# A change to a kernel

A Trainium2 kernel in raw Bass. Each change is traced through the code before it is run; then its result is given, and at the end why.

## The kernel

This version passes the check below.

~~~python
import concourse.bass as bass
from concourse import mybir
from contextlib import ExitStack
F32 = mybir.dt.float32
F32R = mybir.dt.float32r
ALU = mybir.AluOpType
ACT = mybir.ActivationFunctionType
P = 128
KT = 4
B = KT * P
RAW = 4
SPLIT = 5
LAG = 2
AHEAD = 2
TUNE = (1.3, 3.0, 5.0)
SLOPE = 0.01
EPS = 1e-5
LAST = 5
def sweep_blocks(NB):
    def first_sweep(i):
        upper = [(i, j, 1, None) for j in range(i + 1, NB)]
        lower = [(i, j, 1, 2) for j in range(i)]
        row = []
        while upper or lower:
            if upper:
                row.append(upper.pop(0))
            if lower and (len(lower) > 1 or not upper):
                row.append(lower.pop(0))
        return row + [(i, i, 1, 2)]
    blocks = [(i, j, 1, None) for j in range(2, NB) for i in (0, 1)]
    blocks += [(0, 1, 1, None), (0, 0, 1, 2), (1, 0, 1, 2), (1, 1, 1, 2)]
    for i in range(2, NB):
        blocks += first_sweep(i)
    for p in (2, 4):
        up = [(i, j, p, p + 1) for i in range(NB - 2, -1, -1) for j in range(NB - 1, i, -1)]
        down = [(i, j, p + 1, p + 2 if p + 2 <= LAST else None) for i in range(NB) for j in range(i + 1)]
        up.insert(0, up.pop(2))
        down.insert(0, down.pop(2))
        blocks += up + down
    return blocks
def plan(blocks, NB):
    PRODUCT, LAYER, TO_LAYER1, TO_NEXT, TO_Y = 2.6, 0.9, TUNE[0], TUNE[1], TUNE[2]
    LOAD, SPLIT_TIME = 2.8, 2.6
    need, rows, seen = {}, {}, {}
    for t, (i, j, p, q) in enumerate(blocks):
        for kind, r in (("lead", p), ("trail", q)):
            if r:
                need[(r, i)] = need.get((r, i), 0) + 1
                rows[(kind, r, i)] = rows.get((kind, r, i), 0) + 1
    known = {(0, j): 4.0 + 4.0 * ((j - 2) % NB) for j in range(NB)}
    order, jobs, waiting, splits = [], [], [], {}
    slot, ready, loaded = {}, {}, []
    groups, open_groups = {}, {"lead": [], "trail": []}
    bank_free = {"lead": [(0, None), (1, None)], "trail": [(0, None), (1, None)]}
    todo = {("lead", t) for t in range(len(blocks))} | {("trail", t) for t in range(len(blocks)) if blocks[t][3]}
    done = set()
    layer_done = [0, 0, 0]
    now = 0.0
    def take_slot(k, at):
        t = len(slot)
        if t == len(blocks):
            return
        start = max(loaded[-1] if loaded else 2.0, ready[t - RAW] + 2.0 if t >= RAW else 0.0)
        loaded.append(start + LOAD)
        ready[t] = max(loaded[-1], at, ready[t - 1] if t else 0.0) + SPLIT_TIME
        slot[t] = k
        splits.setdefault(len(order) - 1, []).append(t)
    def key_of(kind, t):
        i, _, p, q = blocks[t]
        return (kind, p if kind == "lead" else q, i)
    def when(kind, t):
        key = key_of(kind, t)
        y = (key[1] - 1, blocks[t][1])
        if t not in slot or y not in known or (kind == "trail" and ("lead", t) not in done):
            return None
        if key not in groups and not bank_free[kind]:
            return None
        if need[key[1:]] == 1 and len(jobs) > layer_done[0]:
            return None
        return max(known[y], ready[t])
    def product(kind, t):
        nonlocal now
        key = key_of(kind, t)
        if key not in groups:
            groups[key] = bank_free[kind].pop(0)
        todo.discard((kind, t))
        done.add((kind, t))
        order.append((kind, t))
        now += PRODUCT
        rows[key] -= 1
        need[key[1:]] -= 1
        if rows[key] == 0:
            bank_free[kind].append((groups[key][0], key))
            if need[key[1:]] == 0:
                jobs.append((key[1], key[2], kind, t))
                waiting.append([now + TO_LAYER1, 1, len(jobs) - 1])
        if kind == "trail" or not blocks[t][3]:
            take_slot(slot[t], now)
    for k in range(SPLIT):
        take_slot(k, 0.0)
    while todo or waiting:
        able = [w for w in waiting if w[1] == 3 or layer_done[w[1]] >= w[2]]
        able = [w for w in able if layer_done[w[1] - 1] == w[2]]
        due = [w for w in able if w[0] <= now]
        if due:
            w = min(due, key=lambda w: w[2])
            waiting.remove(w)
            now += LAYER
            order.append((f"layer{w[1]}", w[2]))
            layer_done[w[1] - 1] += 1
            if w[1] < 3:
                waiting.append([now + TO_NEXT, w[1] + 1, w[2]])
            else:
                known[jobs[w[2]][:2]] = now + TO_Y
            continue
        leads = [("lead", t) for t in range(len(blocks)) if ("lead", t) in todo and t in slot]
        trails = [("trail", t) for t in range(len(blocks)) if ("trail", t) in todo and ("lead", t) in done]
        times = {e: when(*e) for e in leads + trails}
        go_lead = [e for e in leads if times[e] is not None and times[e] <= now]
        go_trail = [e for e in trails if times[e] is not None and times[e] <= now]
        if go_trail and (not go_lead or len(trails) > LAG):
            product(*go_trail[0])
        elif go_lead:
            product(*go_lead[0])
        else:
            later = [t for t in list(times.values()) + [w[0] for w in able] if t is not None]
            now = max(now + 0.05, min(later))
    plan.time = now
    return order, jobs, splits, slot, groups
def build(nc, x, adj_blocks, weights, biases, out):
    NB = adj_blocks.shape[0]
    N = NB * B
    blocks = sweep_blocks(NB)
    order, jobs, splits, slot, groups = plan(blocks, NB)
    job_of = {(p, i): m for m, (p, i, _, _) in enumerate(jobs)}
    product_no, last_use = {}, {}
    for kind, a in order:
        if kind in ("lead", "trail"):
            product_no[(kind, a)] = len(product_no) + 1
            last_use[a] = product_no[(kind, a)]
    before_in_slot, holder = {}, {}
    for t in range(len(blocks)):
        before_in_slot[t] = holder.get(slot[t])
        holder[slot[t]] = t
    def row_of(kind, t):
        return (kind, blocks[t][2 if kind == "lead" else 3], blocks[t][0])
    first, last = {}, {}
    for e in product_no:
        first.setdefault(row_of(*e), e)
        last[row_of(*e)] = e
    job_end = {(kind, t): m for m, (_, _, kind, t) in enumerate(jobs)}
    saves = [e for e in product_no if last[row_of(*e)] == e and e not in job_end]
    assert all(kind == "trail" for kind, _ in saves)
    save_no = {e: n + 1 for n, e in enumerate(saves)}
    saved_as = {row_of(*e)[1:]: n for e, n in save_no.items()}
    with ExitStack() as ctx:
        def sbuf(name, shape, dt=F32):
            return ctx.enter_context(nc.sbuf_tensor(name, shape, dt))
        def psum(name):
            return ctx.enter_context(nc.psum_tensor(name, [P, B], F32))
        def sem(name):
            return ctx.enter_context(nc.semaphore(name))
        raw = [sbuf(f"raw{k}", [P, KT * B]) for k in range(RAW)]
        a_hi = [sbuf(f"a_hi{k}", [P, KT * B], F32R) for k in range(SPLIT)]
        a_lo = [sbuf(f"a_lo{k}", [P, KT * B], F32R) for k in range(SPLIT)]
        y_hi = [sbuf(f"y_hi{g}", [P, N], F32R) for g in range(2)]
        y_lo = [sbuf(f"y_lo{g}", [P, N], F32R) for g in range(2)]
        partial = [sbuf(f"partial{i}", [P, B]) for i in range(NB)]
        x0 = sbuf("x0", [P, B])
        h1 = sbuf("h1", [P, B])
        h2 = sbuf("h2", [P, B])
        yv = sbuf("yv", [P, B])
        w_sb = [[sbuf(f"w{s}{n}", [P, P]) for n in range(3)] for s in range(2)]
        b_sb = [[sbuf(f"b{s}{n}", [P, 1]) for n in range(2)] for s in range(2)]
        b3_sb = [sbuf(f"b3_{s}", [P, P]) for s in range(2)]
        stats = sbuf("stats", [P, KT, 6])
        moments = sbuf("moments", [P, NB * KT, 2])
        std = sbuf("std", [P, NB * KT])
        rstd = sbuf("rstd", [P, NB * KT])
        bank = {"lead": [psum(f"lead{k}") for k in range(2)],
                "trail": [psum(f"trail{k}") for k in range(2)]}
        ps1, ps2, ps3 = psum("ps1"), psum("ps2"), psum("ps3")
        weights_landed = sem("weights_landed")
        x_landed = [sem(f"x_landed{j}") for j in range(NB)]
        raw_landed = [sem(f"raw_landed{k}") for k in range(RAW)]
        hi_ready = sem("hi_ready")
        lo_ready = sem("lo_ready")
        products = sem("products")
        saved = sem("saved")
        x0_ready = sem("x0_ready")
        layer_done = [sem(f"layer{n + 1}_done") for n in range(3)]
        bias1_done = sem("bias1_done")
        bias2_done = sem("bias2_done")
        h1_ready = sem("h1_ready")
        h2_ready = sem("h2_ready")
        bias3_done = sem("bias3_done")
        relu3_done = sem("relu3_done")
        y_hi_ready = sem("y_hi_ready")
        y_ready = sem("y_ready")
        norm_step = sem("norm_step")
        var_ready = sem("var_ready")
        std_ready = sem("std_ready")
        centred = sem("centred")
        relu_ready = sem("relu_ready")
        h_ready = sem("h_ready")
        x_again = [sem(f"x_again{i}") for i in range(NB)]
        out_written = sem("out_written")
        block = ctx.enter_context(nc.Block())
        h_order = []
        for _, j, _, _ in blocks:
            if j not in h_order:
                h_order.append(j)
        wanted_by = {[b[1] for b in blocks].index(j): n for n, j in enumerate(h_order)}
        def x_rows(i):
            return x[i * B:(i + 1) * B, :].rearrange("(k p) f -> p k f", p=P)
        def tiles(buf):
            return buf[:, :].rearrange("p (k f) -> p k f", f=P)
        def final(m):
            return jobs[m][0] == LAST
        def y_at(m):
            p, i = jobs[m][:2]
            return (y_hi[p % 2][:, i * B:(i + 1) * B], y_lo[p % 2][:, i * B:(i + 1) * B])
        def splits_before(m):
            return sum(not final(k) for k in range(m))
        @block.sync
        def _(sp):
            for t, (i, j, _, _) in enumerate(blocks):
                if t < NB:
                    sp.dma_start(tiles(partial[h_order[t]]), x_rows(h_order[t])).then_inc(x_landed[h_order[t]], 16)
                if t >= RAW:
                    sp.wait_ge(lo_ready, KT * (t - RAW + 1))
                sp.dma_start(raw[t % RAW][:, :], adj_blocks[i, j, :, :]).then_inc(raw_landed[t % RAW], 16)
        @block.gpsimd
        def _(pool):
            for s in range(2):
                for n in range(3):
                    pool.dma_start(w_sb[s][n][:, :], weights[s][n]).then_inc(weights_landed, 16)
                for n in range(2):
                    pool.dma_start(b_sb[s][n][:, :], biases[s][n].rearrange("(p a) -> p a", a=1))\
                        .then_inc(weights_landed, 16)
                pool.dma_start(b3_sb[s][:, :], biases[s][2].partition_broadcast(P))\
                    .then_inc(weights_landed, 16)
            ends = [m for m in range(len(jobs)) if final(m)]
            def store(m):
                i = jobs[m][1]
                pool.wait_ge(y_ready, m + 1)
                pool.dma_start(out[i * B:(i + 1) * B, :].rearrange("(k p) f -> p k f", p=P),
                               tiles(partial[i])).then_inc(out_written, 16)
            for n, m in enumerate(ends):
                i = jobs[m][1]
                pool.wait_ge(x0_ready, m + 1)
                pool.dma_start(tiles(partial[i]), x_rows(i)).then_inc(x_again[i], 16)
                if n:
                    store(ends[n - 1])
            store(ends[-1])
            pool.wait_ge(out_written, 16 * len(ends))
        @block.scalar
        def _(act):
            def root(n):
                act.wait_ge(var_ready, n + 1)
                at = slice(n * KT, (n + 1) * KT)
                act.activation(std[:, at], std[:, at], ACT.Sqrt).then_inc(std_ready, 1)
            def relu_hi(n):
                j = h_order[n]
                act.wait_ge(centred, n + 1)
                act.activation(y_hi[0][:, j * B:(j + 1) * B], yv[:, :], ACT.Relu).then_inc(relu_ready, 1)
            def split_hi(t, k):
                n = wanted_by.get(t)
                if n is not None and k == 0:
                    if n == 0:
                        root(0)
                    relu_hi(n)
                if k == 0:
                    if before_in_slot[t] is not None:
                        act.wait_ge(products, last_use[before_in_slot[t]])
                    act.wait_ge(raw_landed[t % RAW], 16 * (t // RAW + 1))
                at = slice(k * B, (k + 1) * B)
                act.activation(a_hi[slot[t]][:, at], raw[t % RAW][:, at], ACT.Copy).then_inc(hi_ready, 1)
                if n is not None and k == 1 and n + 1 < NB:
                    root(n + 1)
            for t in splits[-1]:
                for k in range(KT):
                    split_hi(t, k)
            act.wait_ge(weights_landed, 16 * 12)
            tail = []
            for n, (kind, a) in enumerate(order):
                if kind in ("lead", "trail"):
                    for piece in tail:
                        split_hi(*piece)
                    pieces = [(t, k) for t in splits.get(n, []) for k in range(KT)]
                    now = len(pieces) if n + 1 == len(order) or order[n + 1][0] in ("lead", "trail") else AHEAD
                    for piece in pieces[:now]:
                        split_hi(*piece)
                    tail = pieces[now:]
                    continue
                m, s = a, 1 - jobs[a][0] % 2
                if kind == "layer1":
                    act.wait_ge(layer_done[0], m + 1)
                    if m >= 1:
                        act.wait_ge(layer_done[1], m)
                    act.activation(h1[:, :], ps1[:, :], ACT.Identity, bias=b_sb[s][0][:, 0:1]).then_inc(bias1_done, 1)
                elif kind == "layer2":
                    act.wait_ge(layer_done[1], m + 1)
                    if m >= 1:
                        act.wait_ge(layer_done[2], m)
                    act.activation(h2[:, :], ps2[:, :], ACT.Identity, bias=b_sb[s][1][:, 0:1]).then_inc(bias2_done, 1)
                elif not final(m):
                    act.wait_ge(relu3_done, m + 1)
                    act.activation(y_at(m)[0], yv[:, :], ACT.Copy).then_inc(y_hi_ready, 1)
        @block.vector
        def _(dve):
            step = [0]
            def own(ins):
                step[0] += 1
                ins.then_inc(norm_step, 1)
                dve.wait_ge(norm_step, step[0])
            def leaky_relu(h):
                return dve.scalar_tensor_tensor(out=h[:, :], in0=h[:, :], scalar=SLOPE, in1=h[:, :],
                                                op0=ALU.mult, op1=ALU.max)
            def variance(n):
                j = h_order[n]
                dve.wait_ge(x_landed[j], 16)
                for k in range(KT):
                    ins = dve.bn_stats(stats[:, k, :], partial[j][:, k * P:(k + 1) * P])
                own(ins)
                for k in range(KT):
                    ins = dve.bn_aggr(moments[:, n * KT + k, :], stats[:, k, :])
                own(ins)
                at = slice(n * KT, (n + 1) * KT)
                dve.tensor_scalar(std[:, at], moments[:, at, 1], EPS, None, ALU.add).then_inc(var_ready, 1)
            def normalise(n):
                j = h_order[n]
                at = slice(n * KT, (n + 1) * KT)
                dve.wait_ge(std_ready, n + 1)
                own(dve.reciprocal(rstd[:, at], std[:, at]))
                if n:
                    dve.wait_ge(h_ready, n)
                for k in range(KT):
                    c = n * KT + k
                    ins = dve.tensor_scalar(yv[:, k * P:(k + 1) * P], partial[j][:, k * P:(k + 1) * P],
                                            moments[:, c, 0:1], rstd[:, c:c + 1], ALU.subtract, ALU.mult)
                ins.then_inc(centred, 1)
            def relu_lo(n):
                at = slice(h_order[n] * B, (h_order[n] + 1) * B)
                dve.wait_ge(relu_ready, n + 1)
                dve.scalar_tensor_tensor(out=y_lo[0][:, at], in0=yv[:, :], scalar=0.0,
                                         in1=y_hi[0][:, at].bitcast(F32), op0=ALU.max, op1=ALU.subtract)\
                    .then_inc(h_ready, 1)
            def split_lo(t, k):
                n = wanted_by.get(t)
                if n is not None and k == 0:
                    if n == 0:
                        variance(0)
                    normalise(n)
                dve.wait_ge(hi_ready, KT * t + k + 1)
                at = slice(k * B, (k + 1) * B)
                dve.tensor_tensor(a_lo[slot[t]][:, at], raw[t % RAW][:, at],
                                  a_hi[slot[t]][:, at].bitcast(F32), ALU.subtract).then_inc(lo_ready, 1)
                if n is not None and k == 0:
                    relu_lo(n)
                if n is not None and k == 1 and n + 1 < NB:
                    variance(n + 1)
            for t in splits[-1]:
                for k in range(KT):
                    split_lo(t, k)
            dve.wait_ge(weights_landed, 16 * 12)
            tail = []
            for n, (kind, a) in enumerate(order):
                if kind in ("lead", "trail"):
                    t, e = a, (kind, a)
                    src = bank[kind][groups[row_of(kind, t)][0]]
                    for piece in tail:
                        split_lo(*piece)
                    if e in job_end:
                        m = job_end[e]
                        p, i = jobs[m][:2]
                        dve.wait_ge(products, product_no[e])
                        if m >= 1:
                            dve.wait_ge(layer_done[0], m)
                        if (p, i) in saved_as:
                            dve.wait_ge(saved, saved_as[(p, i)])
                            ins = dve.tensor_tensor(x0[:, :], src[:, :], partial[i][:, :], ALU.add)
                        else:
                            ins = dve.tensor_copy(x0[:, :], src[:, :])
                        ins.then_inc(x0_ready, 1)
                    elif e in save_no:
                        i = blocks[t][0]
                        dve.wait_ge(products, product_no[e])
                        dve.tensor_copy(partial[i][:, :], src[:, :]).then_inc(saved, 1)
                    pieces = [(t, k) for t in splits.get(n, []) for k in range(KT)]
                    now = len(pieces) if n + 1 == len(order) or order[n + 1][0] in ("lead", "trail") else AHEAD
                    for piece in pieces[:now]:
                        split_lo(*piece)
                    tail = pieces[now:]
                elif kind in ("layer1", "layer2"):
                    m = a
                    h, biased, ready = (h1, bias1_done, h1_ready) if kind == "layer1" else (h2, bias2_done, h2_ready)
                    dve.wait_ge(biased, m + 1)
                    leaky_relu(h).then_inc(ready, 1)
                elif kind == "layer3":
                    m = a
                    p, i = jobs[m][:2]
                    dve.wait_ge(layer_done[2], m + 1)
                    if m >= 1:
                        dve.wait_ge(y_ready, m)
                    dve.tensor_tensor(tiles(yv), tiles(ps3),
                                      b3_sb[1 - p % 2][:, :].unsqueeze(1).to_broadcast([P, KT, P]),
                                      ALU.add).then_inc(bias3_done, 1)
                    dve.wait_ge(bias3_done, m + 1)
                    leaky_relu(yv).then_inc(relu3_done, 1)
                    if final(m):
                        dve.wait_ge(relu3_done, m + 1)
                        dve.wait_ge(x_again[i], 16)
                        dve.tensor_tensor(partial[i][:, :], partial[i][:, :], yv[:, :], ALU.add)\
                            .then_inc(y_ready, 1)
                    else:
                        hi, lo = y_at(m)
                        dve.wait_ge(y_hi_ready, splits_before(m) + 1)
                        dve.tensor_tensor(lo, yv[:, :], hi.bitcast(F32), ALU.subtract).then_inc(y_ready, 1)
        @block.tensor
        def _(pe):
            pe.wait_ge(weights_landed, 16 * 12)
            for kind, a in order:
                if kind in ("lead", "trail"):
                    t, e = a, (kind, a)
                    i, j, p, q = blocks[t]
                    r = p if kind == "lead" else q
                    row = row_of(kind, t)
                    dst = bank[kind][groups[row][0]][:, :]
                    if r == 1:
                        pe.wait_ge(h_ready, h_order.index(j) + 1)
                    else:
                        pe.wait_ge(y_ready, job_of[(r - 1, j)] + 1)
                    if first[row] == e and groups[row][1]:
                        before = last[groups[row][1]]
                        if before in job_end:
                            pe.wait_ge(x0_ready, job_end[before] + 1)
                        else:
                            pe.wait_ge(saved, save_no[before])
                    for k in range(KT):
                        yk = slice((j * KT + k) * P, (j * KT + k + 1) * P)
                        ak = slice(k * B, (k + 1) * B)
                        yh, yl = y_hi[(r - 1) % 2][:, yk], y_lo[(r - 1) % 2][:, yk]
                        ah, al = a_hi[slot[t]][:, ak], a_lo[slot[t]][:, ak]
                        if kind == "lead":
                            pe.wait_ge(lo_ready, KT * t + k + 1)
                        pe.matmul(dst, yh, ah, start=(first[row] == e and k == 0), stop=False)
                        pe.matmul(dst, yh, al, start=False, stop=False)
                        ins = pe.matmul(dst, yl, ah, start=False, stop=(last[row] == e and k == KT - 1))
                    ins.then_inc(products, 1)
                    continue
                m, s = a, 1 - jobs[a][0] % 2
                w = w_sb[s][int(kind[-1]) - 1][:, :]
                if kind == "layer1":
                    pe.wait_ge(x0_ready, m + 1)
                    if m >= 1:
                        pe.wait_ge(h1_ready, m)
                    pe.matmul(ps1[:, :], w, x0[:, :], start=True, stop=True).then_inc(layer_done[0], 1)
                elif kind == "layer2":
                    pe.wait_ge(h1_ready, m + 1)
                    if m >= 1:
                        pe.wait_ge(h2_ready, m)
                    pe.matmul(ps2[:, :], w, h1[:, :], start=True, stop=True).then_inc(layer_done[1], 1)
                else:
                    pe.wait_ge(h2_ready, m + 1)
                    if m >= 1:
                        pe.wait_ge(bias3_done, m)
                    for k in range(KT):
                        ins = pe.matmul(ps3[:, k * P:(k + 1) * P], h2[:, k * P:(k + 1) * P], w,
                                        start=True, stop=True)
                    ins.then_inc(layer_done[2], 1)
def kernel(x, adj, L0_gnn_v_node_feats, L0_gnn_uv_W1, L0_gnn_uv_b1, L0_gnn_uv_W2, L0_gnn_uv_b2,
           L0_gnn_uv_W3, L0_gnn_uv_b3, L0_gnn_vu_W1, L0_gnn_vu_b1, L0_gnn_vu_W2, L0_gnn_vu_b2,
           L0_gnn_vu_W3, L0_gnn_vu_b3):
    import numpy as np
    import concourse.bacc as bacc
    from concourse.bass_utils import run_bass_kernel_spmd
    x = np.asarray(x)
    nb = x.shape[0] // B
    blocks = np.ascontiguousarray(np.asarray(adj).reshape(nb, B, nb, KT, P).transpose(0, 2, 4, 3, 1)
                                  .reshape(nb, nb, P, KT * B))
    arrays = {"x": x, "adj_blocks": blocks}
    for side, ws in (("uv", (L0_gnn_uv_W1, L0_gnn_uv_W2, L0_gnn_uv_W3)),
                     ("vu", (L0_gnn_vu_W1, L0_gnn_vu_W2, L0_gnn_vu_W3))):
        for n, w in enumerate(ws):
            arrays[f"{side}_w{n + 1}"] = np.asarray(w)
    for side, bs in (("uv", (L0_gnn_uv_b1, L0_gnn_uv_b2, L0_gnn_uv_b3)),
                     ("vu", (L0_gnn_vu_b1, L0_gnn_vu_b2, L0_gnn_vu_b3))):
        for n, b in enumerate(bs):
            arrays[f"{side}_b{n + 1}"] = np.asarray(b)
    nc = bacc.Bacc("TRN2", target_bir_lowering=False, num_devices=1)
    ap = {name: nc.dram_tensor(name, a.shape, mybir.dt.from_np(a.dtype), kind="ExternalInput").ap()
          for name, a in arrays.items()}
    out = nc.dram_tensor("out", x.shape, mybir.dt.from_np(x.dtype), kind="ExternalOutput").ap()
    build(nc, ap["x"], ap["adj_blocks"],
          [[ap[f"{side}_w{n + 1}"] for n in range(3)] for side in ("uv", "vu")],
          [[ap[f"{side}_b{n + 1}"] for n in range(3)] for side in ("uv", "vu")], out)
    return run_bass_kernel_spmd(nc, [arrays], core_ids=[0]).results[0]["out"]
~~~

## The check

Each version is built for the chip and then run in the instruction-level simulator with its race detector on. The run must end, and the outputs must be finite and agree with the reference within bounds. A version can fail by a data race, a semaphore race, a deadlock, NaN or inf, wrong values, a read of memory that it has not written, or a refusal by the build. The simulator fills memory that was never written with NaN and refuses most reads of bytes that still belong to an earlier tile.

## Change 1, to the kernel above

~~~diff
--- before.py
+++ after.py
@@ -177,6 +177,7 @@
         moments = sbuf("moments", [P, NB * KT, 2])
         std = sbuf("std", [P, NB * KT])
         rstd = sbuf("rstd", [P, NB * KT])
+        shift = sbuf("shift", [P, NB * KT])
         bank = {"lead": [psum(f"lead{k}") for k in range(2)],
                 "trail": [psum(f"trail{k}") for k in range(2)]}
         ps1, ps2, ps3 = psum("ps1"), psum("ps2"), psum("ps3")
@@ -200,8 +201,10 @@
         norm_step = sem("norm_step")
         var_ready = sem("var_ready")
         std_ready = sem("std_ready")
-        centred = sem("centred")
+        rstd_ready = sem("rstd_ready")
+        scaled = sem("scaled")
         relu_ready = sem("relu_ready")
+        y0_hi_ready = sem("y0_hi_ready")
         h_ready = sem("h_ready")
         x_again = [sem(f"x_again{i}") for i in range(NB)]
         out_written = sem("out_written")
@@ -224,22 +227,40 @@
             return sum(not final(k) for k in range(m))
         @block.sync
         def _(sp):
+            def load_weights():
+                for s in range(2):
+                    for n in range(3):
+                        sp.dma_start(w_sb[s][n][:, :], weights[s][n]).then_inc(weights_landed, 16)
+                    for n in range(2):
+                        sp.dma_start(b_sb[s][n][:, :], biases[s][n].rearrange("(p a) -> p a", a=1))\
+                            .then_inc(weights_landed, 16)
+                    sp.dma_start(b3_sb[s][:, :], biases[s][2].partition_broadcast(P))\
+                        .then_inc(weights_landed, 16)
             for t, (i, j, _, _) in enumerate(blocks):
                 if t < NB:
                     sp.dma_start(tiles(partial[h_order[t]]), x_rows(h_order[t])).then_inc(x_landed[h_order[t]], 16)
                 if t >= RAW:
                     sp.wait_ge(lo_ready, KT * (t - RAW + 1))
                 sp.dma_start(raw[t % RAW][:, :], adj_blocks[i, j, :, :]).then_inc(raw_landed[t % RAW], 16)
+                if t == NB:
+                    load_weights()
         @block.gpsimd
         def _(pool):
-            for s in range(2):
-                for n in range(3):
-                    pool.dma_start(w_sb[s][n][:, :], weights[s][n]).then_inc(weights_landed, 16)
-                for n in range(2):
-                    pool.dma_start(b_sb[s][n][:, :], biases[s][n].rearrange("(p a) -> p a", a=1))\
-                        .then_inc(weights_landed, 16)
-                pool.dma_start(b3_sb[s][:, :], biases[s][2].partition_broadcast(P))\
-                    .then_inc(weights_landed, 16)
+            for n, j in enumerate(h_order):
+                pool.wait_ge(rstd_ready, n + 1)
+                if n:
+                    pool.wait_ge(h_ready, n)
+                for k in range(KT):
+                    c = n * KT + k
+                    ins = pool.tensor_scalar(yv[:, k * P:(k + 1) * P], partial[j][:, k * P:(k + 1) * P],
+                                             rstd[:, c:c + 1], shift[:, c:c + 1], ALU.mult, ALU.add)
+                ins.then_inc(scaled, 1)
+                pool.wait_ge(scaled, n + 1)
+                pool.tensor_scalar(yv[:, :], yv[:, :], 0.0, None, ALU.max).then_inc(relu_ready, 1)
+                pool.wait_ge(y0_hi_ready, n + 1)
+                at = slice(j * B, (j + 1) * B)
+                pool.tensor_tensor(y_lo[0][:, at], yv[:, :], y_hi[0][:, at].bitcast(F32), ALU.subtract)\
+                    .then_inc(h_ready, 1)
             ends = [m for m in range(len(jobs)) if final(m)]
             def store(m):
                 i = jobs[m][1]
@@ -260,28 +281,28 @@
                 act.wait_ge(var_ready, n + 1)
                 at = slice(n * KT, (n + 1) * KT)
                 act.activation(std[:, at], std[:, at], ACT.Sqrt).then_inc(std_ready, 1)
-            def relu_hi(n):
+            def y0_hi(n):
                 j = h_order[n]
-                act.wait_ge(centred, n + 1)
-                act.activation(y_hi[0][:, j * B:(j + 1) * B], yv[:, :], ACT.Relu).then_inc(relu_ready, 1)
+                act.wait_ge(relu_ready, n + 1)
+                act.activation(y_hi[0][:, j * B:(j + 1) * B], yv[:, :], ACT.Copy).then_inc(y0_hi_ready, 1)
             def split_hi(t, k):
                 n = wanted_by.get(t)
                 if n is not None and k == 0:
                     if n == 0:
                         root(0)
-                    relu_hi(n)
+                    y0_hi(n)
                 if k == 0:
                     if before_in_slot[t] is not None:
                         act.wait_ge(products, last_use[before_in_slot[t]])
                     act.wait_ge(raw_landed[t % RAW], 16 * (t // RAW + 1))
                 at = slice(k * B, (k + 1) * B)
                 act.activation(a_hi[slot[t]][:, at], raw[t % RAW][:, at], ACT.Copy).then_inc(hi_ready, 1)
+                n = wanted_by.get(t - 1)
                 if n is not None and k == 1 and n + 1 < NB:
                     root(n + 1)
             for t in splits[-1]:
                 for k in range(KT):
                     split_hi(t, k)
-            act.wait_ge(weights_landed, 16 * 12)
             tail = []
             for n, (kind, a) in enumerate(order):
                 if kind in ("lead", "trail"):
@@ -295,6 +316,8 @@
                     continue
                 m, s = a, 1 - jobs[a][0] % 2
                 if kind == "layer1":
+                    if m == 0:
+                        act.wait_ge(weights_landed, 16 * 12)
                     act.wait_ge(layer_done[0], m + 1)
                     if m >= 1:
                         act.wait_ge(layer_done[1], m)
@@ -328,42 +351,30 @@
                 own(ins)
                 at = slice(n * KT, (n + 1) * KT)
                 dve.tensor_scalar(std[:, at], moments[:, at, 1], EPS, None, ALU.add).then_inc(var_ready, 1)
-            def normalise(n):
-                j = h_order[n]
+            def scale(n):
                 at = slice(n * KT, (n + 1) * KT)
                 dve.wait_ge(std_ready, n + 1)
                 own(dve.reciprocal(rstd[:, at], std[:, at]))
-                if n:
-                    dve.wait_ge(h_ready, n)
-                for k in range(KT):
-                    c = n * KT + k
-                    ins = dve.tensor_scalar(yv[:, k * P:(k + 1) * P], partial[j][:, k * P:(k + 1) * P],
-                                            moments[:, c, 0:1], rstd[:, c:c + 1], ALU.subtract, ALU.mult)
-                ins.then_inc(centred, 1)
-            def relu_lo(n):
-                at = slice(h_order[n] * B, (h_order[n] + 1) * B)
-                dve.wait_ge(relu_ready, n + 1)
-                dve.scalar_tensor_tensor(out=y_lo[0][:, at], in0=yv[:, :], scalar=0.0,
-                                         in1=y_hi[0][:, at].bitcast(F32), op0=ALU.max, op1=ALU.subtract)\
-                    .then_inc(h_ready, 1)
+                dve.scalar_tensor_tensor(out=shift[:, at], in0=moments[:, at, 0], scalar=-1.0,
+                                         in1=rstd[:, at], op0=ALU.mult, op1=ALU.mult).then_inc(rstd_ready, 1)
             def split_lo(t, k):
                 n = wanted_by.get(t)
                 if n is not None and k == 0:
                     if n == 0:
                         variance(0)
-                    normalise(n)
+                        scale(0)
                 dve.wait_ge(hi_ready, KT * t + k + 1)
                 at = slice(k * B, (k + 1) * B)
                 dve.tensor_tensor(a_lo[slot[t]][:, at], raw[t % RAW][:, at],
                                   a_hi[slot[t]][:, at].bitcast(F32), ALU.subtract).then_inc(lo_ready, 1)
-                if n is not None and k == 0:
-                    relu_lo(n)
                 if n is not None and k == 1 and n + 1 < NB:
                     variance(n + 1)
+                n = wanted_by.get(t - 1)
+                if n is not None and k == 1 and n + 1 < NB:
+                    scale(n + 1)
             for t in splits[-1]:
                 for k in range(KT):
                     split_lo(t, k)
-            dve.wait_ge(weights_landed, 16 * 12)
             tail = []
             for n, (kind, a) in enumerate(order):
                 if kind in ("lead", "trail"):
@@ -400,6 +411,8 @@
                 elif kind == "layer3":
                     m = a
                     p, i = jobs[m][:2]
+                    if m == 0:
+                        dve.wait_ge(weights_landed, 16 * 12)
                     dve.wait_ge(layer_done[2], m + 1)
                     if m >= 1:
                         dve.wait_ge(y_ready, m)
@@ -419,7 +432,6 @@
                         dve.tensor_tensor(lo, yv[:, :], hi.bitcast(F32), ALU.subtract).then_inc(y_ready, 1)
         @block.tensor
         def _(pe):
-            pe.wait_ge(weights_landed, 16 * 12)
             for kind, a in order:
                 if kind in ("lead", "trail"):
                     t, e = a, (kind, a)
@@ -452,6 +464,8 @@
                 m, s = a, 1 - jobs[a][0] % 2
                 w = w_sb[s][int(kind[-1]) - 1][:, :]
                 if kind == "layer1":
+                    if m == 0:
+                        pe.wait_ge(weights_landed, 16 * 12)
                     pe.wait_ge(x0_ready, m + 1)
                     if m >= 1:
                         pe.wait_ge(h1_ready, m)
~~~

### Trace

1. The hunks, in order.
 - A new SBUF tile `shift`, [P, NB*KT] F32.
 - Semaphores: `centred` goes; `rstd_ready`, `scaled` and `y0_hi_ready` arrive; `relu_ready` now means Pool's relu.
 - SP: the 16-multiples on `weights_landed` move here, issued once at `t == NB`.
 - Pool: the weight loads go; a loop over `h_order` now computes `yv`, its relu, and `y_lo[0]`.
 - ACT: `relu_hi` becomes `y0_hi` (a Copy after `relu_ready`), and `root(n + 1)` is called under `wanted_by.get(t - 1)`. The weight wait moves to layer1, `m == 0`.
 - DVE: `normalise` and `relu_lo` go; `scale(n)` makes `rstd` and `shift`. `scale(0)` is called at the first split, and `scale(n + 1)` at k == 1 of the split after the wanted one. The weight wait moves to layer3, `m == 0`.
 - PE: the weight wait moves to layer1, `m == 0`.

2. `shift`. It grows SBUF by 16*NB bytes per partition. Writer: the DVE `scalar_tensor_tensor` in `scale(n)`, over `at = slice(n*KT, (n+1)*KT)`. Its inputs are `moments[:, at, 0]`, closed by `own(ins)` in `variance(n)`, and `rstd[:, at]`, closed by `own(dve.reciprocal(...))`. The value is -mean*rstd, so Pool's x*rstd + shift equals (x - mean)*rstd. Pool reads columns c = n*KT + k after `pool.wait_ge(rstd_ready, n + 1)`. Writer and reader match.

3. Weights. There are 2*(3+2+1) = 12 DMAs of 16, total 192, and every wait is for 16*12, the full count. Is any weight read before a wait? PE reads `w` first at layer1 of m = 0, after its wait; layers 2 and 3 follow on the same queue. ACT reads biases first at layer1, m = 0. DVE reads `b3_sb` first at layer3, m = 0. SP issues the loads after its t = NB transfer, and blocks are more numerous than NB for any NB of 2 or more. Covered.

4. Pool operands. All are SBUF: `yv`, `partial`, `rstd`, `shift`, `y_hi[0]`, `y_lo[0]`. The Trainium skill's GPSIMD page bars only PSUM and warns that consecutive Pool instructions are no barrier between Q7 cores. Here the four `tensor_scalar` pieces write partitions that the same cores read again, and `pool.wait_ge(scaled, n + 1)` stands before the in-place max. Reuse of `yv` for n + 1 waits on `h_ready` n + 1, which follows the subtract, itself after `y0_hi_ready`. So ACT's read of `yv` is also finished.

5. Does Pool read `partial[j]` after it landed? DVE waits on `x_landed[j]` in `variance(n)`, then reaches `rstd_ready` after its own waits, and Pool waits on that. Closed by `rstd_ready`.

6. Where the pieces of column n are called. `wanted_by` maps the first block index of each column to n. The list starts with (0, j), (1, j) for j = 2..NB-1, then (0, 1), (0, 0). For a hand run take NB = 4: indices 0:(0,2), 1:(1,2), 2:(0,3), 3:(1,3), 4:(0,1), 5:(0,0). Thus `h_order` = [2, 3, 1, 0] and `wanted_by` = {0:0, 2:1, 4:2, 5:3}.

7. First trips. DVE at t = 0, k = 0 runs `variance(0)`, then `scale(0)`, which waits on `std_ready` 1. ACT at t = 0, k = 0 runs `root(0)` on `var_ready` 1, then `y0_hi(0)` on `relu_ready` 1. Pool follows `rstd_ready` 1, makes `scaled` 1, then `relu_ready` 1. ACT goes on to `hi_ready` 1. DVE then passes `hi_ready` >= 1. No cycle.

8. Middle trip. DVE at t = 0, k = 1 runs `variance(1)`. At t = 1, k = 1, `wanted_by.get(0)` = 0, so ACT runs `root(1)` after its piece and DVE runs `scale(1)`. At t = 2, ACT's `y0_hi(1)` needs `relu_ready` 2, which needs `rstd_ready` 2, already issued at t = 1. Likewise `variance(2)` is at t = 2, k = 1, and `root(2)`, `scale(2)` at t = 3, k = 1, ahead of t = 4. These close because wanted indices lie two apart.

9. Last trip: do indices 4 and 5, which lie one apart, still have the spacing? DVE at t = 4, k = 1 runs `variance(3)`, giving `var_ready` 4. The next call, `scale(3)`, has `wanted_by.get(t - 1)` = 2 only at t = 5, k = 1. `root(3)` on ACT is likewise at t = 5, k = 1. But `wanted_by.get(5)` = 3, so ACT at t = 5, k = 0 first calls `y0_hi(3)`, which is `act.wait_ge(relu_ready, 4)`.

10. Following that wait.
 - `relu_ready` 4 is Pool's fourth trip, behind `pool.wait_ge(rstd_ready, 4)`.
 - `rstd_ready` 4 comes only from `scale(3)` on DVE, after `split_lo(5, 0)` and the subtract of `split_lo(5, 1)`.
 - `split_lo(5, 0)` stands at `dve.wait_ge(hi_ready, KT * 5 + 1)`, that is 21.
 - The 21st `hi_ready` is ACT's Copy in `split_hi(5, 0)`, behind the `y0_hi(3)` wait.
 - Separately, `scale(3)` would need `std_ready` 4 from `root(3)`, also behind that wait on ACT.
 So ACT waits on Pool, Pool on DVE, and DVE on ACT.

11. Can another path release it? `relu_ready` is incremented only by Pool, once per column; `rstd_ready` only by `scale`; `hi_ready` only by `split_hi`. The skill's PSUM page gives ScalarE, VectorE and GpSimdE strict FIFO queues, so no later instruction slips past. The `tail`/`AHEAD` division keeps k = 0 before k = 1 on both engines. The old code ran `root(n + 1)` at k == 1 of t itself and `normalise` at k == 0 of the next, so adjacent indices were served.

12. Dependence on NB. The value of NB is not printed, but (0, 1) and (0, 0) are neighbours in the list, at 2(NB-2) and 2(NB-2)+1, and are the first uses of columns 1 and 0. The cycle does not depend on timing.

13. Weighing. The Pool chain, the shift algebra and the moved weight waits hold. The spacing of `scale(n + 1)` and `root(n + 1)` fails for the last column on every schedule, before any output is stored. The forecast is a run that stops with ACT, DVE and Pool waiting on one another at the split of the first block of column 0.

Verdict before the run: it deadlocks (chance of passing: 3 in 100).

### Result

The version deadlocked.

~~~text
DeadlockException: Deadlock detected!
simulate(): machine quiescent with 18 timeline(s) still parked — deadlock:
  core 0 I-103: parked on SemWait { wait: SyncWait { sync_type: semaphore, id: 114, ant_name: Some("lo_ready"), wait_mode: sem_ge_imm, wait_value: Some(56), wait_reg: None }, receive_overhead_ns: 0 }
  core 0 I-2281: parked on SemWait { wait: SyncWait { sync_type: semaphore, id: 113, ant_name: Some("hi_ready"), wait_mode: sem_ge_imm, wait_value: Some(53), wait_reg: None }, receive_overhead_ns: 7 }
  core 0 I-4591: parked on SemWait { wait: SyncWait { sync_type: semaphore, id: 136, ant_name: Some("h_ready"), wait_mode: sem_ge_imm, wait_value: Some(8), wait_reg: None }, receive_overhead_ns: 12 }
[cut]
~~~

## Trying a fix

Steps 9 and 10 found it. With NB = 8 the neighbours are t = 12 and 13: I-2281 waits for `hi_ready` 53 = 4*13 + 1, and `h_ready` 8 is column 0. `root` and `scale` must both precede the next wanted split, whatever its distance.

~~~diff
--- before.py
+++ after.py
@@ -298,7 +298,7 @@
                 at = slice(k * B, (k + 1) * B)
                 act.activation(a_hi[slot[t]][:, at], raw[t % RAW][:, at], ACT.Copy).then_inc(hi_ready, 1)
-                n = wanted_by.get(t - 1)
-                if n is not None and k == 1 and n + 1 < NB:
-                    root(n + 1)
+                n = wanted_by.get(t + 1)
+                if n and k == 1:
+                    root(n)
             for t in splits[-1]:
                 for k in range(KT):
@@ -370,7 +370,7 @@
                 if n is not None and k == 1 and n + 1 < NB:
                     variance(n + 1)
-                n = wanted_by.get(t - 1)
-                if n is not None and k == 1 and n + 1 < NB:
-                    scale(n + 1)
+                n = wanted_by.get(t + 1)
+                if n and k == 1:
+                    scale(n)
             for t in splits[-1]:
                 for k in range(KT):
~~~

Columns two apart keep their places. At t = 12, k = 1, DVE now runs `variance(7)` and then `scale(7)`, while ACT runs `root(7)`, all before `y0_hi(7)` at t = 13. Each `root` and `scale` still runs once per column, and no tile is added. The remaining risk is a hidden race on `yv` or `partial`, but `h_ready` 8 precedes every layer 3 through PE's products, so a pass is likely. Chance of passing: 88 in 100.

The patched version passed the check.

The run confirms that the deadlock is gone and that the change's other lines pass together with the patch, which was not run on a chip. The patch cures the fault: `root(7)` and `scale(7)` now precede `y0_hi(7)`. For column 0 it gives up the block between `variance(7)` and `scale(7)`, so DVE waits there for ACT's root. Calling `variance(7)` a block earlier, at t = 11, would give that block back, but only together with the patch: alone it leaves `root(7)` and `scale(7)` at t = 13 and the deadlock with them. It was not tried.

## Why change 1 failed

The rule comes from the code: what a split's first piece waits for must stand, in the queue of each engine that supplies it, ahead of every wait that depends on that piece. The try's statement that `root` and `scale` must precede the next wanted split is stricter than this: inside that split, `root(n)` ahead of `y0_hi(n)` on ACT and `scale(n)` ahead of the `hi_ready` wait on DVE would also do, as `root(0)` and `scale(0)` stand at t = 0. A call hung on `wanted_by.get(t - 1)` at k == 1 keeps this only when consecutive first-use blocks are not adjacent. Before the change `root(n + 1)` ran in block t itself. A chip would hang too, since these waits are unconditional and the queues of these engines are FIFO (not run).

The trace in hindsight. The forecast was right, by the true cause. Steps 9 and 10 decided it, with NB = 4 as the hand case: indices 4 and 5 there correspond to 12 and 13 in the run.

Step 12 left NB open because it is not printed; its positions 2(NB-2) and 2(NB-2)+1 hold for the NB of 8 that the message gives. The failing run left the arithmetic of `shift` untested; the patched version keeps those lines and passed.

To carry over. When a change delays a producer's call to k == 1 of the block after the one that triggers it, list the trigger indices and check that no two are adjacent, since a consumer at the start of the next block would then wait ahead of its own producer.
